# A change to a kernel

A Trainium2 kernel in raw Bass. Each change is traced through the code before it is run; then its result is given, and at the end why.

## The inputs

From the reference program:

~~~python
kernel_name = 'mk_adj_ffn_d2_adj_256_032f1b'
~~~

The reference program's inputs, by name, type and shape:

~~~text
x: float32 [128, 64, 256]
adj: int32 [128, 64, 64]
L0_gnn_W: float32 [256, 256]
L0_gnn_a: float32 [512, 1]
L0_ffn_router_w: float32 [8, 256]
L0_ffn_w1: float32 [8, 256, 256]
L0_ffn_b1: float32 [8, 256]
L0_ffn_w2: float32 [8, 256, 256]
L0_ffn_b2: float32 [8, 256]
L1_gnn_W: float32 [256, 256]
L1_gnn_a: float32 [512, 1]
L1_ffn_Wg: float32 [256, 8]
L1_ffn_bg: float32 [8]
L1_ffn_bias: float32 [8]
L1_ffn_W1: float32 [8, 256, 512]
L1_ffn_b1: float32 [8, 512]
L1_ffn_W2: float32 [8, 512, 256]
L1_ffn_b2: float32 [8, 256]
~~~

## The kernel

This version passes the check below. Parts that the changes do not touch are left out, as marked.

~~~python
import concourse.bass as bass
from concourse import mybir
from contextlib import ExitStack
F32 = mybir.dt.float32
F16 = mybir.dt.float16
BF16 = mybir.dt.bfloat16
I16 = mybir.dt.int16
I32 = mybir.dt.int32
U32 = mybir.dt.uint32
U8 = mybir.dt.uint8
ALU = mybir.AluOpType
ACT = mybir.ActivationFunctionType
AX = mybir.AxisListType
P = 128
GRAPHS = 128
NODES = 64
D = 256
KC = D // P
TOKENS = GRAPHS * NODES
TILES = TOKENS // P
WA = D + 2
GT = 8
GROUPS = TILES // GT
E = 8
TOPK = 2
SLOT = 256
ST = SLOT // P
SU = 4
MIXED = E // 2
PHASES = (1, TOPK)
BIG = [TOKENS * TOPK // SLOT // n for n in PHASES]
RUN = [n + MIXED for n in BIG]
KEYS = [n + ST * MIXED for n in BIG]
SLOTS = [n * m for n, m in zip(PHASES, RUN)]
STILES = [n * ST for n in SLOTS]
TURN = (SU, 2 * SU)
TURNS = [(n - 2) // m for n, m in zip(BIG, TURN)]
SV = SU * ST
AHEAD_G = 12
ROW = 2 * D + TOPK
RING = 2 * SU
EARLY = 7
HID = (256, 512)
NEG_BIG = -9000000000000000.0
EPS = 1e-5
LEAK = 0.2
WSCALE = 64.0
# ... lines 48 to 53 stand in the diff
def at(n):
    return n + AHEAD
def build(nc, x_in, adj, W_gnn, a_gnn, router, gate_b, gate_bias, w1, b1, w2, b2, out):
    ctx = ExitStack()
    with ctx:
        def sb(name, shape, dt=F32):
            return ctx.enter_context(nc.sbuf_tensor(name, shape, dt))
        def sem(name):
            return ctx.enter_context(nc.semaphore(name))
        def sem2(name):
            return [ctx.enter_context(nc.semaphore(f"{name}_{L}")) if single_layer.get(name, L) == L else None for L in range(2)]
        single_layer = {"pool_diag": 0, "pool_rstd": 0, "mask_ready": 0, "scaled": 0, "act_diag": 1, "rstd_ready": 1, "high_ready": 1, "x_plus_y": 0,
                        "combined": 0, "gates_ready": 1, "row_done": 1, "low_mm": 1, "low_done": 1, "squares_done": 1, "mean_ready": 1}
# ... lines 67 to 93 left out
        wg_sb = sb("wg_sb", [P, 2 * KC * WA])
        rt_sb = sb("rt_sb", [P, 2 * KC * E])
        rt_rows = sb("rt_rows", [E, D])
        rt16 = sb("rt16", [P, 2 * KC * 2 * E], F16)
# ... lines 98 to 102 left out
        names = ["mean", "rstd", "nmr", "s1", "s2", "ta", "tb", "tc", "w1", "w2",
                 "m1", "m2", "rk", "lo0", "hi0", "lo1", "hi1", "rs2", "nm2", "var", "sd", "td"]
        col = {n: cols[:, k * TILES:(k + 1) * TILES] for k, n in enumerate(names)}
        pos_both = sb("pos_both", [P, PAIRS], I32)
        pos_i = [pos_both[:, k * TILES:(k + 1) * TILES] for k in range(TOPK)]
        gates = cols[:, names.index("w1") * TILES:(names.index("w1") + TOPK) * TILES]
        gather_row = sb("gather_row", [P, max(STILES)], U32)
        scatter_row = sb("scatter_row", [P, max(STILES)], U32)
        early_row = scatter_row[:, 0:ST * EARLY]
        slot_expert = sb("slot_expert", [1, TOPK * max(KEYS)], I32)
        slot_block = sb("slot_block", [1, TOPK * max(KEYS)], I32)
        ex = sb("ex", [P, TOPK * (12 * E + 1)])
        ex_i = sb("ex_i", [P, TOPK * 3 * E], I32)
# ... lines 116 to 126 left out
        xT = carve(2 * 2 * D, 0)
        Wh = [carve(GT * WA) for _ in range(2)]
# ... lines 129 to 144 left out
        big_a, big_b = ([carve(512) for f in range(TOPK)] for k in range(2))
        eqm, sc, M1, M2 = (carve(256, 9 * 512 if k == 0 else None).bitcast(F16) for k in range(4))
        cmp_t = carve(max(n * m for n, m in zip(PHASES, KEYS)) * E)
        cmp_small = carve(TOPK * E * E)
        msum = carve(256).bitcast(F16)
        past = carve(TOPK * (max(KEYS) + E))
# ... lines 151 to 164 left out
        assert (RING + EARLY) * ST * ROW <= TILES * D
        bank = [ctx.enter_context(nc.psum_tensor(f"bank{k}", [P, 512], F32)) for k in range(8)]
        go = sem("go")
        pool_tick = sem("pool_tick")
        const_pool = sem("const_pool")
        const_ready = sem("const_ready")
        gnn_in = sem2("gnn_in")
        small_in = sem("small_in")
        b2_in = sem("b2_in")
        setup_dve = sem("setup_dve")
        setup_mm = sem("setup_mm")
        x_loaded = [sem(f"x_loaded_{k}") for k in range(4)]
        adj_loaded = [sem(f"adj_loaded_{k}") for k in range(2)]
        x_stored, gates_stored = sem("x_stored"), sem("gates_stored")
        weights_loaded = [sem2(f"weights_loaded_{k}") for k in range(2)]
# ... lines 180 to 189 stand in the diff
        tables_ready, mask_ready, pool_diag, pool_rstd, scaled, split_done, yl_ready = by_pool = [sem2(n) for n in (
            "tables_ready", "mask_ready", "pool_diag", "pool_rstd", "scaled", "split_done", "yl_ready")]
        xT_mm, Wh_mm, E_mm, PT_mm, H_mm, yT_mm, logit_mm, rank_mm, inv_mm, T_mm, h_mm, o_mm, low_mm = by_pe = [sem2(n) for n in (
            "xT_mm", "Wh_mm", "E_mm", "PT_mm", "H_mm", "yT_mm", "logit_mm", "rank_mm", "inv_mm", "T_mm", "h_mm", "o_mm", "low_mm")]
        (act_diag, exp_done, PT_ev, Wh_ev, elu_exp, xT_ev, y_ready, sd_ready, high_ready, e2_ready, h_act, x_plus_y, yT_act, low_done, squares_done) = by_act = [sem2(n) for n in (
            "act_diag", "exp_done", "PT_ev", "Wh_ev", "elu_exp", "xT_ev", "y_ready", "sd_ready",
            "high_ready", "e2_ready", "h_act", "x_plus_y", "yT_act", "low_done", "squares_done")]
        (combined, var_ready, rstd_ready, sm_ready, norm_ready, relu_added, x_done, rs2_ready, hi_ready, yT_ev, gap_ready,
         msum_ready, gates_ready, hot_ready, slots_ready, T_ev, h_high, h_split, o_ev, row_done, mean_ready) = by_dve = [sem2(n) for n in (
            "combined", "var_ready", "rstd_ready", "sm_ready", "norm_ready", "relu_added", "x_done", "rs2_ready", "hi_ready",
            "yT_ev", "gap_ready", "msum_ready", "gates_ready", "hot_ready", "slots_ready", "T_ev", "h_high", "h_split", "o_ev", "row_done", "mean_ready")]
        def credit(eng, sems):
# ... lines 202 to 241 left out
        def one(name, t, n=1):
            return cut(cols, names.index(name) * TILES + t, n)
        def bc(a, n):
            return a.rearrange("p (m one) -> p m one", one=1).to_broadcast([P, a.shape[1], n])
        def rows(a, n):
            return a.rearrange("p (one m) -> p one m", one=1).to_broadcast([P, n, a.shape[1]])
        def w1_at(L, e, hl, kc, fc):
            return cut(WREG, e + ((hl * KC + kc) * HID[L] + fc * P), P)
# ... lines 250 to 255 left out
        def of_slots(eng, table, L, slots, per):
# ... lines 257 to 260 left out
            first = f * KEYS[L] + (BIG[L] + ST * (r - BIG[L]) if mixed[0] else r)
            regs = slot_regs[eng, table.name][:len(slots) + sum(mixed)]
            eng.reg_load(regs, cut(table, first, len(regs)))
            values = iter([eng.snap(r, min_val=0, max_val=(E - 1) * per) for r in regs])
            return [(next(values), next(values)) if m else (next(values),) for m in mixed]
        def phase(s, L, more=0):
            return [(n // RUN[L], n % RUN[L]) for n in range(s, min(s + more, SLOTS[L]))]
        def all_slots(eng, L, table, per, ahead, slot, apart=()):
            def by_number(f, first, last):
                for s in range(f * RUN[L] + first, f * RUN[L] + last, SU):
                    es = of_slots(eng, table, L, phase(s, L, SU + ahead), per)
                    for u in range(SU):
                        slot(s + u, s + u, 0, es[u:u + ahead + 1])
            for f in range(PHASES[L]):
                T = TURN[L]
                begin = 1 if f in apart else 0
                by_number(f, 0, begin * T)
                with eng.Fori(begin, TURNS[L]) as i:
                    es = of_slots(eng, table, L, [(f, i * T + u) for u in range(T + ahead)], per)
                    for u in range(T):
                        slot(f * RUN[L] + i * T + u, f * RUN[L] + u, i, es[u:u + ahead + 1])
                by_number(f, TURNS[L] * T, RUN[L])
        def rows_of():
            return token_rows.rearrange("(t p) c -> p t c", p=P)
        def hot(a, n):
            return a[:, 0:n * BATCH].rearrange("p (c l t) -> p c l t", c=BATCH // 2, t=2)
# ... lines 287 to 292 stand in the diff
        def _(sp):
            sp.sem_inc(go, 1)
            for L in range(2):
                for h in range(4):
                    sp.sem_inc(y_stored[h][L], 16)
            for u in range(SU):
                sp.sem_inc(stored[u], 16)
            def load_gnn(L):
                for c in range(KC):
                    sp.dma_start(wg(L, c, 0, D), W_gnn[L][c * P:(c + 1) * P, :]).then_inc(gnn_in[L], 16)
                sp.dma_start(a_rows[:, L * 2 * D:(L + 1) * 2 * D],
                             a_gnn[L].rearrange("f one -> one f").to_broadcast([P, 2 * D])).then_inc(gnn_in[L], 16)
# ... lines 305 to 328 left out
            sp.dma_start(rt_sb[:, KC * E:2 * KC * E].rearrange("p (k n) -> p k n", k=KC),
                         router[1].rearrange("(k p) n -> p k n", p=P)).then_inc(small_in, 16)
            for k, v in enumerate((gate_b, gate_bias)):
                sp.dma_start(gb_bc[:, k * E:(k + 1) * E],
                             v.rearrange("(one e) -> one e", one=1).to_broadcast([P, E])).then_inc(small_in, 16)
            for L in range(2):
                F = HID[L]
# ... lines 336 to 338 left out
                def fetch_weights(e, k):
                    n = F // P if k else KC
# ... lines 341 to 362 left out
                sp.dma_start(b2_bc[:], b2[L].rearrange("(one e) d -> one (e d)", one=1).to_broadcast([P, E * D])).then_inc(b2_in, 16)
# ... lines 364 to 393 left out
        def _(pool):
# ... lines 395 to 430 left out
            def inverse_root(g):
                v, r, u = (one(n, g * GT, GT) for n in ("var", "rstd", "ta"))
                pool.wait_ge(var_ready[0], at(g + 1))
                for k in range(3):
# ... lines 435 to 440 left out
                    else:
                        ins.then_inc(pool_rstd[0], 1)
            for L in range(2):
                F = HID[L]
# ... lines 445 to 448 left out
                    nc.gpsimd.tensor_scalar(stage, stage, WSCALE, None, ALU.mult).then_inc(scaled[L], 1)
                    loop_wait(pool, scaled[L], at(e * 4 + 2 * k + 1))
                    nc.gpsimd.tensor_copy(hi, stage).then_inc(scaled[L], 1)
                    loop_wait(pool, scaled[L], at(e * 4 + 2 * k + 2))
                    nc.gpsimd.tensor_tensor(lo, stage, hi, ALU.subtract).then_inc(split_done[L], 1)
                def no_edges(g):
                    pool.wait_ge(adj_loaded[g % 2], 16 * (g // 2) + 16)
                    nc.gpsimd.tensor_scalar(no_edge[:, g * 512:(g + 1) * 512], adj_sb[g % 2], 0, None, ALU.is_le).then_inc(mask_ready[L], 1)
                def diagonal(g):
                    pool.wait_ge(Wh_ev[L], at(GT * g + GT))
                    pool.wait_ge(E_mm[L], at(g))
                    nc.gpsimd.tensor_tensor(diag.rearrange("p (t j) -> p t j", t=GT), rows(stacked_id[:], GT),
# ... lines 461 to 476 stand in the diff
                                       allow_small_or_imprecise_dtypes=True).then_inc(tables_ready[L], 1)
                def low_part(e, k):
                    stage, hi, lo = weight_parts(L, e, k)
                    pool.wait_ge(high_ready[L], at(e * 2 + k + 1))
                    nc.gpsimd.tensor_tensor(lo, stage, hi, ALU.subtract).then_inc(split_done[L], 1)
                if L == 0:
                    inverse_root(0)
                    no_edges(0)
                    inverse_root(1)
                    diagonal(0)
                    no_edges(1)
                    later_constants()
# ... lines 489 to 537 left out
                def fetch_early(s):
                    j = s - RUN[1]
                    for a in range(ST):
# ... lines 541 to 543 left out
                        ).then_inc(early_in[j // 4], 16)
# ... lines 545 to 562 left out
                else:
# ... lines 564 to 569 left out
                    for s in range(R, R + EARLY):
# ... lines 571 to 575 left out
                    for s in range(R, 2 * R):
                        scatter(s)
                        if s + EARLY < 2 * R:
                            fetch(s + EARLY)
                        if s + 4 < R + EARLY:
                            fetch(s + 4)
        @block.tensor
        def _(pe):
            credit(pe, by_pe)
            mm = nc.tensor.matmul
            pe.wait_ge(const_ready, 1)
            def column_sums(L):
                pe.wait_ge(gnn_in[L], 48)
                for c in range(KC):
                    last = mm(bank[4][:, 0:D], ones32[:], wg(L, c, 0, D), start=c == 0, stop=c == KC - 1)
                last.then_inc(setup_mm, 1)
            column_sums(0)
            def turn_x(L, n, q):
                if L == 0:
                    c = 2 * n + q // 2
                    pe.wait_ge(x_loaded[c % 4], 16 * (c // 4) + 16)
                else:
                    pe.wait_ge(combined[0], at(GT * n + 2 * q + 2))
                pe.wait_ge(xT_ev[L], at(4 * n + q - 1))
                for a in range(2):
                    for c in range(KC):
                        last = nc.tensor.transpose(bank[q % 2][:, (2 * a + c) * P:(2 * a + c + 1) * P],
                                                   xs(n * GT + 2 * q + a)[:, c * P:(c + 1) * P], ident[:])
                last.then_inc(xT_mm[L], 1)
            def project(L, n, q):
# ... lines 606 to 615 stand in the diff
                pe.wait_ge(sm_ready[L], at(n))
                mm(bank[4][:], same_graph[:], diag, start=True, stop=False)
                mm(bank[4][:].rearrange("p (t j) -> p t j", t=GT), ident[:], bc(s1_up if L else s_of(n, 0), NODES),
                   start=False, stop=True).then_inc(E_mm[L], 1)
            def turn_probs(L, g):
                pe.wait_ge(norm_ready[L], at(g + 1))
                pe.wait_ge(PT_ev[L], at(g))
                for t in range(GT):
                    for r in range(2):
                        pr = slice(r * NODES, (r + 1) * NODES)
                        last = mm(bank[5][pr, t * NODES:(t + 1) * NODES], scores[pr, t * NODES:(t + 1) * NODES],
                                  ident[pr, pr], start=True, stop=True)
                last.then_inc(PT_mm[L], 1)
# ... lines 629 to 634 stand in the diff
                              Wh[g % 2][:, j * WA:j * WA + D], start=True, stop=True)
                last.then_inc(H_mm[L], 1)
            for L in range(2):
                F = HID[L]
                FC = F // P
                turn_x(L, 0, 0)
                turn_x(L, 0, 1)
# ... lines 642 to 649 stand in the diff
                edges(L, 0)
                for g in range(GROUPS):
                    n = g + 1
                    if n < GROUPS:
                        turn_x(L, n, 0)
                        turn_x(L, n, 1)
                        project(L, n, 0)
                        turn_x(L, n, 2)
                        project(L, n, 1)
                        turn_x(L, n, 3)
                    turn_probs(L, g)
                    if L == 0 and g == 3:
                        pe.wait_ge(sm_ready[L], at(g + 1))
                        column_sums(1)
                    if L == 0 and g == 5:
# ... lines 665 to 667 left out
                        for c in range(KC):
                            last = nc.tensor.transpose(bank[4][:, c * E:(c + 1) * E], rt_rows[:, c * P:(c + 1) * P], ident[0:E, 0:E])
                        last.then_inc(setup_mm, 1)
# ... lines 671 to 684 left out
                def turn_tokens(i, q):
                    pe.wait_ge(yl_ready[L], at(i * 8 + q + 1))
                    yT_copied(pe, L, i, q - 2)
                    for j in range(8):
                        last = nc.tensor.transpose(bank[q % 2][:, j * (P // 2):(j + 1) * (P // 2)].bitcast(F16),
                                                   y16[:, (8 * q + j) * P:(8 * q + j + 1) * P], ident16[:])
                    last.then_inc(yT_mm[L], 1)
                def logits(i, q):
                    p = i * 8 + q - 1
                    yT_copied(pe, L, i, q - 1)
                    for a in range(2):
                        for yh, kc in ((0, 0), (1, 0), (1, 1), (0, 1)):
                            n = E if yh else 2 * E
                            b = ((q - 1) % 2 * 8 + 4 * a + yh * KC + kc) * P
                            last = mm(cut(bank[6 + a], p * 2 * E, n), yT[:, b:b + P],
                                      rt16[:, (L * KC + kc) * 2 * E:(L * KC + kc) * 2 * E + n],
                                      start=(yh, kc) == (0, 0), stop=(yh, kc) == (0, 1))
                    last.then_inc(logit_mm[L], 1)
# ... lines 703 to 713 left out
                def low_part(j):
                    stage, hi, _ = weight_parts(1, E // 2 + j // 2, j % 2)
                    pe.wait_ge(high_ready[1], at(E + 1 + j + 1))
                    for h in range(2):
# ... lines 718 to 720 left out
                        mm(bank[(5, 2)[h]][:], ident[:], stage[:, half], start=True, stop=False)
                        mm(bank[(5, 2)[h]][:], minus16[:], hi[:, half], start=False, stop=True).then_inc(low_mm[1], 1)
# ... lines 723 to 726 left out
                for f, picks in enumerate((M1, M2) if L else (msum,)):
                    mm(bank[3 * f][:], before16[:], picks[:, 0:512], start=True, stop=True)
                    last = mm(bank[3 * f + 1][:], ones16[:], picks[:, 0:512], start=True, stop=True)
                last.then_inc(rank_mm[L], 1)
# ... lines 731 to 734 left out
                for g in range(PAIRS // BATCH):
# ... lines 736 to 740 left out
                    for b in range(BATCH):
                        last = mm(bank[2][:, f * nt:f * nt + wide], hot(lane_hot[g % 2], P)[:, b // 2, :, b % 2],
                                  hot(block_hot[g % 2], wide)[:, b // 2, :, b % 2],
                                  start=g % batches == 0 and b == 0, stop=(g + 1) % batches == 0 and b == BATCH - 1)
                    last.then_inc(inv_mm[L], 1)
                def turn_over(s, u, i):
# ... lines 747 to 750 left out
                    elif isinstance(s, int) and RUN[1] <= s < RUN[1] + EARLY:
                        pe.wait_ge(early_in[(s - RUN[1]) // 4], early_from + 16 * ST * min(4, EARLY - (s - RUN[1]) // 4 * 4))
# ... lines 753 to 756 left out
                    for j in range(4):
                        for a in range(ST):
                            last = nc.tensor.transpose(bank[u % 2][:, (j * ST + a) * (P // 2):(j * ST + a + 1) * (P // 2)].bitcast(F16),
                                                       source[a][:, j * P:(j + 1) * P], ident16[:])
                    last.then_inc(T_mm[L], 1)
                def hidden(s, u, e):
                    loop_wait(pe, T_ev[L], at(s + 1))
                    width = SLOT // len(e)
                    for fc in range(FC):
                        for a, ea in enumerate(e):
                            n = 0
                            h0 = (fc % 2) * SLOT + a * width
                            hb = bank[2 + 2 * (u % 2) + fc // 2][:, h0:h0 + width]
                            for kc in range(KC):
                                for wh, yh in ((0, 0), (0, 1), (1, 0)):
                                    tb = ((u % 2) * 4 + yh * KC + kc) * SLOT + a * width
                                    last = mm(hb, w1_at(L, ea, wh, kc, fc), tT[:, tb:tb + width], start=n == 0, stop=n == 3 * KC - 1)
                                    n += 1
                    last.then_inc(h_mm[L], 1)
                def output(s, u, e):
                    pe.wait_ge(h_split[L], at(s + 1))
                    loop_wait(pe, o_ev[L], at(s - 1))
                    ob = [bank[6 + u % 2][:, a * D:(a + 1) * D] for a in range(ST)]
                    hb = (u % 2) * 4 * SLOT
                    for a in range(ST):
                        for fc in range(FC):
                            for n, (hsrc, wh) in enumerate(((hid_hi, 0), (hid_lo, 0), (hid_hi, 1))):
                                h0 = hb + fc * SLOT + a * P
                                last = mm(ob[a], hsrc[:, h0:h0 + P], w2_at(L, e[a % len(e)], wh, fc), start=fc == 0 and n == 0,
                                          stop=fc == FC - 1 and n == 2)
                    last.then_inc(o_mm[L], 1)
# ... lines 788 to 795 left out
                first = of_slots(pe, slot_block, L, phase(0, L, 2), 8 * F)
                turn_over(0, 0, 0)
                hidden(0, 0, first[0])
                turn_over(1, 1, 0)
                turn_over(2, 2, 0)
                hidden(1, 1, first[1])
                all_slots(pe, L, slot_block, 8 * F, 2, slot, (1,))
        @block.scalar
        def _(act):
            credit(act, by_act)
            A = nc.scalar.activation
            def copy_xT(L, n, q):
                act.wait_ge(xT_mm[L], at(4 * n + q + 1))
                act.wait_ge(Wh_mm[L], at(GT * n + 2 * q - 2))
                A(xT[:, (q % 2) * 512:(q % 2 + 1) * 512], bank[q % 2][:], ACT.Copy).then_inc(xT_ev[L], 1)
# ... lines 811 to 820 stand in the diff
                act.wait_ge(E_mm[L], at(n))
                for j in range(GT):
                    A(diag[:, j * NODES:(j + 1) * NODES], stacked_id[:], ACT.Identity, scale=s_of(n, 1)[:, j:j + 1])
                A(s1_up, s_of(n, 0), ACT.Identity, bias=plus_two[:]).then_inc(act_diag[L], 1)
            def squares(g, h):
                act.wait_ge(mean_ready[1], at(2 * g + h + 1))
                act.wait_ge(squares_done[1], at(2 * g + h))
                for t in range(g * GT + 4 * h, g * GT + 4 * h + 4):
                    ins = A(squared[t % 4], xs(t), ACT.Square, bias=one("tb", t), accum_out=one("var", t))
                ins.then_inc(squares_done[1], 1)
            def exponent(L, g):
                act.wait_ge(sm_ready[L], at(g + 1))
                A(scores, scores, ACT.Exp).then_inc(exp_done[L], 1)
            def copy_probs(L, g):
                act.wait_ge(PT_mm[L], at(g + 1))
                act.wait_ge(H_mm[L], at(4 * g))
                for r in range(2):
                    pr = slice(r * NODES, (r + 1) * NODES)
                    ins = A(probsT.rearrange("p (t c) -> p t c", t=GT)[pr, :, r * NODES:(r + 1) * NODES],
                            bank[5][pr, :].rearrange("p (t j) -> p t j", t=GT), ACT.Copy)
                ins.then_inc(PT_ev[L], 1)
            def exp_of_rows(L, g, q):
                act.wait_ge(H_mm[L], at(4 * g + q + 1))
                act.wait_ge(x_done[L], at(4 * g + q - 1))
                A(elu_e[q % 2], bank[6 + q % 2][:], ACT.Exp, bias=plus_one[:]).then_inc(elu_exp[L], 1)
            def high_part(L, e, k):
                stage, hi, _ = weight_parts(L, e, k)
                act.wait_ge(weights_loaded[k][L], e * 16 + 16)
                A(hi, stage, ACT.Copy, scale=WSCALE)
                A(stage, stage, ACT.Copy, scale=WSCALE).then_inc(high_ready[L], 1)
            for L in range(2):
                F = HID[L]
                FC = F // P
                if L == 1:
                    squares(0, 0)
# ... lines 856 to 869 stand in the diff
                    squares(1, 0)
                    squares(1, 1)
                for g in range(GROUPS):
                    n = g + 1
                    if n < GROUPS:
                        copy_xT(L, n, 0)
                        copy_xT(L, n, 1)
                        if L == 0:
                            scale_rows(L, n, 0)
                    exponent(L, g)
                    if L == 1:
                        high_part(L, g // 2, g % 2)
                    if n < GROUPS:
                        if L == 1:
                            scale_rows(L, n, 0)
                        scale_rows(L, n, 1)
                        copy_xT(L, n, 2)
                        scale_rows(L, n, 2)
                        scale_rows(L, n, 3)
                        copy_xT(L, n, 3)
                    copy_probs(L, g)
                    if n < GROUPS:
                        scale_rows(L, n, 4)
                        scale_rows(L, n, 5)
                    exp_of_rows(L, g, 0)
                    if n < GROUPS:
                        scale_rows(L, n, 6)
                        scale_rows(L, n, 7)
# ... lines 898 to 900 left out
                    ahead = L == 1 and g + 2 < GROUPS
                    exp_of_rows(L, g, 2)
                    if ahead:
                        squares(g + 2, 0)
                    exp_of_rows(L, g, 3)
                    if ahead:
                        squares(g + 2, 1)
                act.wait_ge(var_ready[L], at(1 if L else GROUPS + 1))
                A(col["sd"], col["var"], ACT.Sqrt, bias=eps_col[:]).then_inc(sd_ready[L], 1)
                act.wait_ge(rs2_ready[L], at(1))
                def normalise(i, q):
                    p = i * 4 + q
                    loop_wait(act, yl_ready[L], at(p - 3))
                    for a in range(2):
                        t = 2 * p + a
                        b = (2 * q + a) * D
                        ins = A(y32[:, b:b + D], xs(t), ACT.Identity, scale=one("rs2", t), bias=one("nm2", t))
                    ins.then_inc(y_ready[L], 1)
                def copy_yT(i):
# ... lines 920 to 922 left out
                    A(yT[:, 1024:2048], bank[1][:].bitcast(F16), ACT.Copy).then_inc(yT_act[L], 1)
# ... lines 924 to 931 left out
                def copy_low(j):
                    _, _, lo = weight_parts(1, E // 2 + j // 2, j % 2)
                    for h in range(2):
                        act.wait_ge(low_mm[1], at(2 * j + h + 1))
                        A(lo[:, h * 512:(h + 1) * 512], bank[(5, 2)[h]][:], ACT.Copy, scale=WSCALE).then_inc(low_done[1], 1)
                if L == 1:
                    A(minus16[:], ident16[:], ACT.Copy, scale=-1.0 / WSCALE).then_inc(high_ready[1], 1)
                    for j in range(E):
# ... lines 940 to 942 left out
                        A(hi, stage, ACT.Copy, scale=WSCALE).then_inc(high_ready[1], 1)
# ... lines 944 to 947 left out
                A(col["ta"], col["tb"], ACT.Exp).then_inc(e2_ready[L], 1)
                if L == 0:
                    with act.Fori(0, TILES // 8) as i:
                        for v in range(8):
                            t = i * 8 + v
                            ins = A(xs(t), xs(t), ACT.Identity, scale=one("rstd", t), bias=one("nm2", t))
                        ins.then_inc(x_plus_y[L], 1)
                def activate(s, u, e):
# ... lines 956 to 959 left out
                    for fc in range(FC):
                        for a, ea in enumerate(e):
                            h0, b0 = ((u % 2) * 4 + fc) * SLOT + a * width, (fc % 2) * SLOT + a * width
                            ins = A(hid[:, h0:h0 + width], bank[2 + 2 * (u % 2) + fc // 2][:, b0:b0 + width],
# ... lines 964 to 968 left out
                if L == 1:
                    act.wait_ge(gates_ready[1], at(1))
                    with nc.allow_non_contiguous_dma(reason="two gates at the end of each token's row"):
                        act.dma_start(rows_of()[:, :, 2 * D:ROW], gates[:].rearrange("p (t k) -> p t k", k=TOPK)).then_inc(gates_stored, 16)
                act.wait_ge(slots_ready[L], at(1))
                first = of_slots(act, slot_expert, L, phase(0, L, 2), 1)
                for s in range(2):
                    activate(s, s, first[s])
                all_slots(act, L, slot_expert, 1, 2, slot)
        @block.vector
        def _(dve):
# ... lines 980 to 984 left out
            def st(k):
                return stats3[:, :, k:k + 1].rearrange("p t one -> p (t one)")
            def router_setup():
                dve.wait_ge(const_ready, 3)
                dve.wait_ge(setup_mm, 3)
                ch.mark(V.tensor_copy(rt_sb[:, 0:KC * E], bank[4][:, 0:KC * E]))
# ... lines 991 to 998 left out
            def centre_weights(L):
                dve.wait_ge(setup_mm, L + 1)
                for c in range(KC):
                    ch.mark(stt(wg(L, c, 0, D), bank[4][:, 0:D], -1.0 / D, wg(L, c, 0, D), ALU.mult, ALU.add))
                ch.wait()
                for c in range(KC):
                    for j in range(2):
                        ch.mark(stt(junk, wg(L, c, 0, D), 1.0, a_rows[:, (2 * L + j) * D:(2 * L + j + 1) * D], ALU.mult, ALU.mult,
                                    accum_out=wg(L, c, D + j, 1)))
# ... lines 1008 to 1011 left out
            def mean_var(L):
                ch.mark(tt(col["ta"], st(1), st(4), ALU.add))
                ch.mark(tt(col["tb"], st(1), st(4), ALU.subtract))
                ch.mark(tt(col["tc"], st(2), st(5), ALU.add))
                ch.wait()
                ch.mark(ts(col["mean"], col["ta"], 0.5, None, ALU.mult))
                ch.mark(stt(col["td"], col["tb"], 0.25, col["tb"], ALU.mult, ALU.mult))
                ch.wait()
                stt(col["var"], col["tc"], 1.0 / D, col["td"], ALU.mult, ALU.add).then_inc(var_ready[L], 1)
            def rstd_of(L, n, r, m):
                dve.wait_ge(sd_ready[L], at(n))
                ch.mark(V.reciprocal(col[r], col["sd"]))
                ch.wait()
                ch.mark(stt(col[m], col["mean"], -1.0, col[r], ALU.mult, ALU.mult))
                ch.wait()
            def bn(t):
                ch.mark(V.bn_stats(stats[:, t * 6:(t + 1) * 6], xs(t)))
# ... lines 1029 to 1039 stand in the diff
                        ins = stt(xs(t), ring0[:, o:o + D], one(f"w{k + 1}", t), xs(t), ALU.mult, ALU.add,
                                  **(dict(accum_out=one("mean", t)) if k else {}))
                        if k:
                            ins.then_inc(combined[0], 1)
                    if k == 0:
                        ch.mark(ins)
                        ch.wait()
                dve.wait_ge(combined[0], at(t0 + 4))
                ts(one("tb", t0, 4), one("mean", t0, 4), -1.0 / D, None, ALU.mult).then_inc(mean_ready[1], 1)
            def first_stats(L, g, h):
                for t in range(g * GT + 4 * h, g * GT + 4 * h + 4):
                    c = t // 4
                    dve.wait_ge(x_loaded[c % 4], 16 * (c // 4) + 16)
                    bn(t)
            def first_norm(L, g):
                ch.wait()
                b, c, d = (one(n, g * GT, GT) for n in ("tb", "tc", "td"))
                ch.mark(tt(b, cut(st(1), g * GT, GT), cut(st(4), g * GT, GT), ALU.subtract))
                ch.mark(tt(c, cut(st(2), g * GT, GT), cut(st(5), g * GT, GT), ALU.add))
                ch.wait()
                ch.mark(stt(d, b, 0.25, b, ALU.mult, ALU.mult))
                ch.wait()
                v, r = (one(n, g * GT, GT) for n in ("var", "rstd"))
                ch.mark(ts(c, c, 1.0 / D, EPS, ALU.mult, ALU.add))
                ch.wait()
# ... lines 1065 to 1073 stand in the diff
                for k in range(3):
                    ch.wait()
                    ch.mark(tt(u, r_, r_, ALU.mult))
                    ch.wait()
                    ch.mark(stt(u, u, -0.5, v, ALU.mult, ALU.mult))
                    ch.wait()
                    ins = stt(r_, u, 1.5, r_, ALU.add, ALU.mult)
                    if k < 2:
                        ch.mark(ins)
                ins.then_inc(rstd_ready[1], 1)
            def soft(L, g):
                dve.wait_ge(E_mm[L], at(g + 1))
                dve.wait_ge(PT_mm[L], at(g))
                if L == 0:
                    dve.wait_ge(mask_ready[0], at(g + 1))
                ch.mark(stt(scores, no_edge[:, g * 512:(g + 1) * 512], NEG_BIG, bank[4][:], ALU.mult, ALU.add))
# ... lines 1090 to 1092 left out
                    ch.wait()
                s3 = scores.rearrange("p (t j) -> p t j", t=GT)
                ch.mark(V.tensor_reduce(row_max, s3, AX.X, ALU.max))
                ch.wait()
                tt(s3, s3, bc(row_max, NODES), ALU.subtract).then_inc(sm_ready[L], 1)
            def normalise_probs(L, g):
                s3 = scores.rearrange("p (t j) -> p t j", t=GT)
                dve.wait_ge(exp_done[L], at(g + 1))
                ch.mark(V.tensor_reduce(row_sum, s3, AX.X, ALU.add))
                ch.wait()
                ch.mark(V.reciprocal(rinv, row_sum))
                ch.wait()
# ... lines 1105 to 1111 stand in the diff
                dve.wait_ge(elu_exp[L], at(4 * g + q + 1))
                dve.wait_ge(relu_added[L], at(4 * g + q + 1))
                stt(xs(t, 2), elu_e[q % 2], 1.0, xs(t, 2), ALU.min, ALU.add).then_inc(x_done[L], 1)
            def second_stats(L, g):
                dve.wait_ge(x_done[L], at(4 * g + 4))
                for t in range(g * GT, (g + 1) * GT):
                    bn(t)
            for L in range(2):
                F = HID[L]
                FC = F // P
                if L == 1:
                    ch.mark(V.memset(probsT, 0.0))
                for g in range(2):
# ... lines 1125 to 1141 stand in the diff
                        add_exp(L, g - 1, 2 + (L == 0))
                    normalise_probs(L, g)
                    if g and L == 1:
                        add_exp(L, g - 1, 3)
                    if g:
                        second_stats(L, g - 1)
                    if L == 0:
                        if ahead:
                            first_stats(L, g + 2, 0)
                        add_relu(L, g, 0)
                        add_exp(L, g, 0)
                        if ahead:
                            first_stats(L, g + 2, 1)
                        add_relu(L, g, 1)
                        add_exp(L, g, 1)
                        if ahead:
                            first_norm(L, g + 2)
                        if g == 3:
                            centre_weights(1)
                        if g == 5:
                            router_setup()
                        add_relu(L, g, 2)
                        add_exp(L, g, 2)
                    else:
                        if ahead:
                            for h in range(2):
                                add_outputs(g + 2, h)
                        add_relu(L, g, 0)
                        add_relu(L, g, 1)
                        add_exp(L, g, 0)
                        add_relu(L, g, 2)
                        add_exp(L, g, 1)
                add_relu(L, GROUPS - 1, 3)
                if L == 1:
                    add_exp(L, GROUPS - 1, 2)
                add_exp(L, GROUPS - 1, 3)
                second_stats(L, GROUPS - 1)
                ch.wait()
                mean_var(L)
                rstd_of(L, 1, "rs2", "nm2")
                if L == 0:
                    ch.mark(ts(col["rstd"], col["rs2"], 1.0, None, ALU.add))
                    ch.wait()
# ... lines 1185 to 1187 left out
                def cut_tokens(i, q, first):
# ... lines 1189 to 1196 left out
                    if not (first and q < 2) and (q - 2) % 4 != 3:
                        loop_wait(dve, yT_mm[L], at(p - 1))
                        loop_wait(dve, logit_mm[L], at(p - 3))
                        V.tensor_copy(yT[:, v * 1024:(v + 1) * 1024], bank[v][:].bitcast(F16)).then_inc(yT_ev[L], 1)
# ... lines 1201 to 1213 left out
                for a in range(2):
                    ch.mark(ts(by_pair(lg2, a), by_pair(bank[6 + a][:], 1), 1.0 / WSCALE, None, ALU.mult))
                ch.wait()
                for a in range(2):
                    ch.mark(stt(by_pair(lg, a), by_pair(bank[6 + a][:], 0), 1.0 / WSCALE, by_pair(lg2, a), ALU.mult, ALU.add))
# ... lines 1219 to 1247 left out
                def table_of(start, n):
                    return ex[:, TOPK * start:TOPK * start + ph * n]
# ... lines 1250 to 1260 left out
                for f in range(ph):
                    ch.mark(V.tensor_copy(et(big_a[f]), bank[3 * f + 1][:].rearrange("p (t e) -> p e t", e=E)))
# ... lines 1263 to 1266 left out
                count_i, units_i = ex_i[:, 0:ph * E], ex_i[:, TOPK * E:TOPK * E + ph * 2 * E]
                for f in range(ph):
                    ch.mark(ts(of(count_i, f).rearrange("p (e one) -> p e one", one=1), et(big_b[f])[:, :, TILES - 1:TILES],
# ... lines 1270 to 1292 left out
                for f in range(ph):
                    ch.mark(tt(et(big_a[f]), et(big_a[f]), bank[3 * f][:].rearrange("p (t e) -> p e t", e=E), ALU.add))
# ... lines 1295 to 1305 left out
                places = cols[:, names.index("lo0") * TILES:(names.index("lo0") + TOPK) * TILES]
# ... lines 1307 to 1310 left out
                for k in range(TOPK):
# ... lines 1312 to 1327 left out
                def gate_values(w1, w2):
                    dve.wait_ge(e2_ready[L], at(1))
                    ch.mark(ts(col["tc"], col["ta"], 1.0, None, ALU.add))
# ... lines 1331 to 1333 left out
                    return tt(w2, col["ta"], w1, ALU.mult)
                by_gate = gates[:].rearrange("p (t k) -> p k t", k=TOPK)
                dve.wait_ge(tables_ready[L], at(2))
                for g in range(PAIRS // BATCH):
# ... lines 1338 to 1343 left out
                    def numbers(a, first, n):
                        return a[:, 2 * first:2 * (first + n)].rearrange("p (one l t) -> p one l t", one=1, t=2).to_broadcast([P, BATCH // 2, n, 2])
                    def per_pair(a, n):
                        return a.rearrange("p (c one t) -> p c one t", one=1, t=2).to_broadcast([P, BATCH // 2, n, 2])
# ... lines 1348 to 1355 left out
                    elif f == 0:
# ... lines 1357 to 1367 left out
                row0 = lambda a, n: a[0:1, :].rearrange("p (one e) -> p one e", one=1).to_broadcast([1, n, E])
                key = lambda n: slot_key[L][0:1, 0:n].rearrange("p (s one) -> p s one", one=1).to_broadcast([1, n, E])
# ... lines 1370 to 1372 left out
                to_slot, to_small = past[0:1, 0:ph * keys], past[0:1, TOPK * max(KEYS):TOPK * max(KEYS) + ph * E]
# ... lines 1374 to 1399 left out
                codes = bank[2][:, 0:nt * (2 * ph - 1)].bitcast(I32)
                ts(gather_row[:, 0:nt].bitcast(I32), codes[:, 0:nt], 16, TOKENS - 1, ALU.arith_shift_right, ALU.bitwise_and).then_inc(slots_ready[L], 1)
                if L == 1:
                    ts(early_row.bitcast(I32), codes[:, nt:nt + ST * EARLY], 16, TOKENS - 1, ALU.arith_shift_right,
# ... lines 1404 to 1407 left out
                def copy_T(s, u):
                    loop_wait(dve, T_mm[L], at(s + 1))
                    loop_wait(dve, h_mm[L], at(s - 1))
                    V.tensor_copy(tT[:, (u % 2) * 4 * SLOT:(u % 2 + 1) * 4 * SLOT], bank[u % 2][:].bitcast(F16)).then_inc(T_ev[L], 1)
# ... lines 1412 to 1418 left out
                def copy_out(s, u, i, e):
# ... lines 1420 to 1423 left out
                    for a, ea in enumerate(e):
                        o0 = u % SU * ST * D + a * width
                        ins = stt(o_sb[:, o0:o0 + width].rearrange("p (a d) -> p a d", d=D),
                                  bank[6 + u % 2][:, a * width:(a + 1) * width].rearrange("p (a d) -> p a d", d=D), 1.0 / WSCALE,
# ... lines 1428 to 1479 left out
~~~

## The check

Each version is built for the chip and then run in the instruction-level simulator with its race detector on. The run must end, and the outputs must be finite and agree with the reference within bounds. A version can fail by a data race, a semaphore race, a deadlock, NaN or inf, wrong values, a read of memory that it has not written, or a refusal by the build. The simulator fills memory that was never written with NaN and refuses most reads of bytes that still belong to an earlier tile. The race detector takes semaphore waits and drains, with what follows from them, as order. Queue order serves between TensorE's matmuls and transposes, except in the row-tile case below; on another engine it does not order a compute instruction's write after an earlier compute instruction's read, whatever the distance. It also counts as data races, when nothing orders them, two engines on one PSUM bank and 32-partition quadrant, reads included; two matmuls from different row tiles of one tiling mode into one bank and quadrant; and two Pool instructions in which different Q7 cores both read or both write the same 16 partitions, the cores being counted from each operand's start partition. A wait on an engine's compute instruction covers its earlier compute instructions. Most reads of SBUF or PSUM bytes last written under another tensor's name are refused, padding included.

## Change 1, to the kernel above

~~~diff
--- before.py
+++ after.py
@@ -48,6 +48,7 @@
 AHEAD = 16
 PAIRS = TOPK * TILES
 BATCH = 16
+FIRST_BANKS = (2, 3, 5, 6, 7)
 FIRST_CODE = TOKENS
 PLACE_CODE = 1 << 14
 ROOT_GUESS = 0x5F3759DF
@@ -180,10 +181,9 @@
         y_stored = [sem2(f"y_stored_{k}") for k in range(4)]
         gathered = [sem(f"gathered_{k}") for k in range(SU)]
         stored = [sem(f"stored_{k}") for k in range(SU)]
-        y_landed = [sem(f"y_landed_{k}") for k in range(TOPK)]
+        y_gathered = [sem(f"y_gathered_{k}") for k in range(4)]
         rows_in = [sem(f"rows_in_{k}") for k in range(RING)]
-        y_first = [sem(f"y_first_{k}") for k in range(2)]
-        early_in, early_from = y_first[0:(EARLY + 3) // 4], 16 * TOPK * 4
+        early_in, early_from = y_gathered[0:(EARLY + 3) // 4], 16 * TOPK * TILES // 4
         scattered = [sem(f"scattered_{k}") for k in range(RING)]
         row_stored = [(stored[k], 16 + 16 * (SLOTS[0] // SU)) for k in range(SU)] + [(x_loaded[k], 16 * (TILES // 16)) for k in range(RING - SU)]
         own = sem("dve_own")
@@ -287,6 +287,12 @@
         def wg(L, c, start, n):
             o = (L * KC + c) * WA + start
             return wg_sb[:, o:o + n]
+        def bank_of(t):
+            return FIRST_BANKS[t] if t < len(FIRST_BANKS) else 2 + t % 2
+        def Wh_bank(t):
+            return bank[bank_of(t)][:, 0:WA]
+        def bank_free(t):
+            return max((u + 1 for u in range(t) if bank_of(u) == bank_of(t)), default=0)
         def s_of(g, j):
             return Wh[g % 2].rearrange("p (t c) -> p t c", c=WA)[:, :, D + j:D + j + 1].rearrange("p t one -> p (t one)")
         @block.sync
@@ -461,16 +467,14 @@
                                             bc(s_of(g, 1), NODES), ALU.mult).then_inc(pool_diag[L], 1)
                 def gather_outputs(g):
                     for t in range(g * GT, (g + 1) * GT):
-                        if g >= 2 and t % 4 == 0:
-                            pool.wait_ge(combined[0], at(t - 2 * GT + 4))
+                        if t >= 2 * GT and t % 2 == 0:
+                            pool.wait_ge(xT_mm[1], at((t - 2 * GT) // 2 + 1))
                         for k in range(TOPK):
-                            if t > GT:
-                                pool.wait_ge(y_landed[k], 16 * (t - GT))
                             o = (TOPK * (t % (2 * GT)) + k) * D
                             nc.gpsimd.indirect_dma_start(
                                 out=ring0[:, o:o + D], out_offset=None, in_=yslots,
                                 in_offset=bass.IndirectOffsetOnAxis(ap=pos_i[k][:, t:t + 1].bitcast(U32), axis=0)
-                            ).then_inc(y_landed[k] if t >= GT else y_first[t // 4], 16)
+                            ).then_inc(y_gathered[t // 4 % 4], 16)
                 def one_hot_rows():
                     for t_, n in ((lanes, P), (blocks, max(STILES))):
                         nc.gpsimd.iota(t_.rearrange("p (l t) -> p l t", t=2), pattern=[[1, n], [0, 2]], base=0, channel_multiplier=0,
@@ -606,10 +610,11 @@
                 pe.wait_ge(xT_ev[L], at(4 * n + q + 1))
                 for a in range(2):
                     t = GT * n + 2 * q + a
-                    pe.wait_ge(Wh_ev[L], at(t - 1))
+                    if bank_free(t):
+                        pe.wait_ge(Wh_ev[L], at(bank_free(t)))
                     for c in range(KC):
                         b = (q % 2) * 512 + (2 * a + c) * P
-                        last = mm(bank[2 + t % 2][:, 0:WA], xT[:, b:b + P], wg(L, c, 0, WA), start=c == 0, stop=c == KC - 1)
+                        last = mm(Wh_bank(t), xT[:, b:b + P], wg(L, c, 0, WA), start=c == 0, stop=c == KC - 1)
                     last.then_inc(Wh_mm[L], 1)
             def edges(L, n):
                 pe.wait_ge((act_diag if L else pool_diag)[L], at(n + 1))
@@ -629,6 +634,7 @@
             def attend(L, g, q):
                 pe.wait_ge(PT_ev[L], at(g + 1))
                 pe.wait_ge(relu_added[L], at(4 * g + q - 1))
+                pe.wait_ge(elu_exp[L], at(4 * g + q - 1))
                 for a in range(2):
                     j = 2 * q + a
                     last = mm(bank[6 + q % 2][:, a * D:(a + 1) * D], probsT[:, j * P:(j + 1) * P],
@@ -642,8 +648,11 @@
                 pe.wait_ge(setup_dve, L + 1)
                 pe.wait_ge(const_ready, 2)
                 project(L, 0, 0)
-                turn_x(L, 0, 2)
+                if L == 0:
+                    turn_x(L, 0, 2)
                 project(L, 0, 1)
+                if L == 1:
+                    turn_x(L, 0, 2)
                 turn_x(L, 0, 3)
                 project(L, 0, 2)
                 project(L, 0, 3)
@@ -811,10 +820,12 @@
             def scale_rows(L, n, j):
                 t = GT * n + j
                 if j == 0:
-                    act.wait_ge((rstd_ready if L else pool_rstd)[L], at(n + 1))
+                    act.wait_ge((rstd_ready if L else pool_rstd)[L], at(n + 1 + (L == 1 and n > 0)))
                     act.wait_ge(H_mm[L], at(4 * n - 4))
+                if L == 1 and t == 4:
+                    act.wait_ge(rstd_ready[1], at(2))
                 act.wait_ge(Wh_mm[L], at(t + 1))
-                A(Wh[n % 2][:, j * WA:(j + 1) * WA], bank[2 + t % 2][:, 0:WA], ACT.Identity,
+                A(Wh[n % 2][:, j * WA:(j + 1) * WA], Wh_bank(t), ACT.Identity,
                   scale=one("rstd", t), bias=minus_one[:]).then_inc(Wh_ev[L], 1)
             def diagonal(L, n):
                 act.wait_ge(Wh_ev[L], at(GT * n + GT))
@@ -856,14 +867,12 @@
                 copy_xT(L, 0, 0)
                 copy_xT(L, 0, 1)
                 if L == 1:
+                    for j in range(4):
+                        scale_rows(L, 0, j)
                     squares(0, 1)
-                scale_rows(L, 0, 0)
-                scale_rows(L, 0, 1)
                 copy_xT(L, 0, 2)
-                scale_rows(L, 0, 2)
-                scale_rows(L, 0, 3)
                 copy_xT(L, 0, 3)
-                for j in range(4, GT):
+                for j in range(4 * L, GT):
                     scale_rows(L, 0, j)
                 if L == 1:
                     diagonal(L, 0)
@@ -1029,11 +1038,7 @@
             def add_outputs(g, h):
                 t0 = g * GT + 4 * h
                 dve.wait_ge(x_plus_y[0], at(TILES // 8))
-                if g == 0:
-                    dve.wait_ge(y_first[h], 16 * TOPK * 4)
-                else:
-                    for k in range(TOPK):
-                        dve.wait_ge(y_landed[k], 16 * (t0 + 4 - GT))
+                dve.wait_ge(y_gathered[t0 // 4 % 4], 128 * (g // 2 + 1))
                 for k in range(TOPK):
                     for t in range(t0, t0 + 4):
                         o = (TOPK * (t % (2 * GT)) + k) * D
@@ -1065,9 +1070,9 @@
                 ch.mark(tt(v, c, d, ALU.add))
                 ch.wait()
                 ts(r.bitcast(I32), v.bitcast(I32), -0.5, float(ROOT_GUESS), ALU.mult, ALU.add).then_inc(var_ready[0], 1)
-            def first_rstd(g):
-                v, r_, u = (one(n, g * GT, GT) for n in ("var", "rstd", "ta"))
-                dve.wait_ge(squares_done[1], at(2 * g + 2))
+            def first_rstd(first, n):
+                v, r_, u = (one(c, first, n) for c in ("var", "rstd", "ta"))
+                dve.wait_ge(squares_done[1], at((first + n) // 4))
                 ch.mark(ts(v, v, 1.0 / D, EPS, ALU.mult, ALU.add))
                 ch.wait()
                 ch.mark(ts(r_.bitcast(I32), v.bitcast(I32), -0.5, float(ROOT_GUESS), ALU.mult, ALU.add))
@@ -1105,7 +1110,7 @@
                 tt(s3, s3, bc(rinv, NODES), ALU.mult).then_inc(norm_ready[L], 1)
             def add_relu(L, g, q):
                 t = g * GT + 2 * q
-                dve.wait_ge(elu_exp[L], at(4 * g + q + 1))
+                dve.wait_ge(H_mm[L], at(4 * g + q + 1))
                 stt(xs(t, 2), bank[6 + q % 2][:], -1.0, xs(t, 2), ALU.max, ALU.add).then_inc(relu_added[L], 1)
             def add_exp(L, g, q):
                 t = g * GT + 2 * q
@@ -1125,17 +1130,17 @@
                     for h in range(2):
                         if L == 1:
                             add_outputs(g, h)
+                            if g == 0:
+                                first_rstd(4 * h, 4)
                         else:
                             first_stats(L, g, h)
                     if L == 0:
                         first_norm(L, g)
-                    elif g == 0:
-                        first_rstd(0)
                 for g in range(GROUPS):
                     ahead = g + 2 < GROUPS
                     soft(L, g)
                     if L == 1 and g + 1 < GROUPS:
-                        first_rstd(g + 1)
+                        first_rstd((g + 1) * GT, GT)
                     if g:
                         add_relu(L, g - 1, 3)
                     if g:
~~~

### Trace

1. Hunks in order.
- `FIRST_BANKS = (2, 3, 5, 6, 7)`: new constant.
- `y_landed` and `y_first` give way to four `y_gathered`; `early_in` is the first two of them; `early_from` = 16·2·64/4 = 512.
- `bank_of`, `Wh_bank`, `bank_free`: PSUM bank of projection tile t and the `Wh_ev` count that frees it.
- `gather_outputs`: the `ring0` slot wait moves from `combined[0]` to `xT_mm[1]`; the `y_landed` throttle goes; increments go to `y_gathered[t // 4 % 4]`.
- `project`: writes `Wh_bank(t)`, waits `Wh_ev` at `bank_free(t)`.
- `attend`: adds a wait on `elu_exp`; banks 6, 7.
- TensorE opening: for L = 1, `turn_x(L, 0, 2)` moves after `project(L, 0, 1)`.
- `scale_rows`: new `rstd_ready` counts; reads `Wh_bank(t)`.
- ScalarE opening: order of `scale_rows`, `squares`, `copy_xT`.
- `add_outputs`: waits `y_gathered` at 128·(g//2+1).
- `first_rstd(first, n)`: column range and `squares_done` count.
- `add_relu`: waits `H_mm` in place of `elu_exp`; banks 6, 7.
- VectorE opening: `first_rstd` in two halves for group 0.

2. Bank map. Tiles t = 0..4 use banks 2, 3, 5, 6, 7 with `bank_free` 0. Then t = 5 uses bank 3 (free 2), t = 6 bank 2 (free 1), t = 7 bank 3 (free 6), t = 8 bank 2 (free 7), t = 9 bank 3 (free 8), t = 63 bank 3 (free 62). From t = 7 on the count equals the old `t - 1`. WA = 258 fp32 columns fit a bank of 512. Can `turn_probs(L, 0)` write bank 5, or `attend(L, 0, q)` banks 6 and 7, while ScalarE still reads tiles 2, 3, 4? TensorE has by then passed `Wh_ev >= at(6)` at t = 7, which covers the reads of tiles 0..5. That wait closes it. The last layer-0 readers of banks 5 to 7, before layer 1 opens, sit partly in lines left out.

3. Opening for L = 0, deadlock? ScalarE now runs `copy_xT` 0, 1, 2, 3 before any `scale_rows`. `copy_xT(0, 0, 2)` needs `xT_mm` at(3) and `Wh_mm` at(2); `copy_xT(0, 0, 3)` needs `xT_mm` at(4) and `Wh_mm` at(4). TensorE produces those with tiles 0..3, none of which waits on `Wh_ev`; `turn_x` q = 2, 3 wait on `xT_ev` at(1), at(2). The first `Wh_ev` wait is at t = 5, inside `project(0, 0, 2)`, after both copies are free to run. No cycle forms.

4. Opening for L = 1. VectorE: `add_outputs(0, 0)`, `first_rstd(0, 4)` (needs `squares_done` at(1)), `add_outputs(0, 1)`, `first_rstd(4, 4)` (at(2)). ScalarE: `squares(0, 0)`, two copies, `scale_rows` 0..3 (needs `rstd_ready` at(1), `Wh_mm` at(1..4)), `squares(0, 1)`. TensorE gives tiles 0..3 through `project(1, 0, 0)` and `project(1, 0, 1)` before `turn_x(1, 0, 2)`, which needs `combined` at(6). `add_outputs(0, 1)` supplies that and `mean_ready` at(2). `rstd_ready` reads 1 and 2 after the halves and n + 2 after group n, matching `n + 1 + (L == 1 and n > 0)` and the wait at t == 4. `first_rstd(8, 8)` waits at(4) and `first_rstd(56, 8)` at(16), equal to the old 2g + 2. The counts agree.

5. Gather semaphores. A chunk of four tiles issues 8 DMAs, 128 in all. Even groups use semaphores 0 and 1, odd groups 2 and 3. For g = 0 the wait is 128, for g = 3 it is 256, for g = 7 it is 512, which is `early_from`. Can a later chunk's increments meet an earlier wait? At t = 16 Pool waits `xT_mm[1]` at(1); `turn_x(1, 0, 0)` waits `combined` at(2), which VectorE raises after passing `y_gathered[0] >= 128`. At t = 20 Pool waits at(3), hence `combined` at(6), past `y_gathered[1] >= 128`. The same chain frees the ring: t = 16, 17 overwrite the slots of tiles 0, 1, whose k = 1 reads raise `combined` to 2, and a wait on those covers the earlier k = 0 reads. At t = 62 the wait is at(24), group 5, q = 3, `combined` at(48), tiles 46 and 47. The slots are free. The call sites of `gather_outputs` are left out.

6. `attend`. The old `relu_added` wait implied `elu_exp`, since `add_relu` followed it. The new `pe.wait_ge(elu_exp[L], at(4 * g + q - 1))` restores the order of TensorE's write after ScalarE's read of the same bank two steps back: at g = 0, q = 2 it waits at(1), the Exp of q = 0 on bank 6. For q = 0, 1 of g = 0 the values are 15 and 16, no higher than the `relu_added` wait beside them; the body of `credit` is left out. The write side is ordered.

7. `add_relu` against `exp_of_rows`. ScalarE runs `A(elu_e[q % 2], bank[6 + q % 2][:], ACT.Exp, ...)` after `H_mm` at(4g+q+1) and `x_done` at(4g+q-1). VectorE runs `stt(xs(t, 2), bank[6 + q % 2][:], -1.0, ...)`, now after `H_mm` at(4g+q+1) alone. Both read all 128 partitions of one bank. Does anything order the two reads?
- L = 0, g = 0, q = 0, bank 6: VectorE's last wait on ScalarE is `exp_done` at(1) in `normalise_probs`, and `H_mm` at(1) implies `PT_ev` at(1) from `copy_probs`. Both precede `exp_of_rows(0, 0, 0)` on ScalarE. ScalarE's `x_done` wait is at(-1), which names no VectorE instruction. Neither read follows the other.
- q = 1, bank 7: VectorE has passed `elu_exp` at(1) in `add_exp(0, 0, 0)`, which covers the Exp of q = 0 only. ScalarE waits `x_done` at(0). Unordered again.
- g = 3, q = 2, bank 6: ScalarE waits `x_done` at(13), the `add_exp` of q = 0; VectorE has seen `elu_exp` at(14), the Exp of q = 1. The Exp of q = 2 is number 15.
- g = 7, q = 3, bank 7: `elu_exp` at(31) seen, the Exp in question is number 32.

The `elu_exp` wait in `add_exp` comes after `add_relu`, too late to order it. The Trainium skill, "PSUM — Partial Sum Buffer", states that a ScalarE read and a VectorE read on one bank and quadrant collide, raise an error and mostly return wrong data. The check counts that pair as a data race, reads included. The removed wait was the only printed order between them.

8. Weighing. Steps 2 to 6 close on printed lines, with small parts left out, and the gather and `rstd_ready` changes act only in layer 1. The fault of step 7 is a missing order on every schedule and is met in layer 0, group 0, at `add_relu(0, 0, 0)` against `exp_of_rows(0, 0, 0)` on bank 6. The version is expected to build and then stop on a PSUM bank conflict reported as a data race.

Verdict before the run: it fails with a data race (chance of passing: 3 in 100).

### Result

The version failed with a data race.

~~~text
PsumBankConflict: PSUM bank conflict (core 0): Activation READ(bank6) and the earlier DVE READ(bank6) both use PSUM bank 6, partitions 0-31, and nothing orders them: the earlier instruction is DVE instruction #46 and engine Activation is only synchronized with DVE instructions through #41.
Prior Instruction I-22794 : DVE TensorScalarPtr wait:S[H_mm_0]>=17 out=[dt.float32@X_set:[[16384, 128], [1, 512]]] in=[dt.float32@bank6_set:[[512, 128], [1, 512]], -1, dt.float32@X_set:[[16384, 128], [1, 512]]] op0=AluOpType.max reverse0=False op1=AluOpType.add reverse1=False apply_transpose=False is_tensor_scalar_addr=False is_scalar_tensor_tensor=True is_tensor_tensor_scan=False negate_second_output=False  update:S[relu_added_0]++1
Current Instruction I-18882 : ACT Activation wait:S[x_done_0]>=15 out=[dt.float32@arena_set+6688:[[9888, 128], [1, 512]]] in=[dt.float32@bank6_set:[[512, 128], [1, 512]], dt.float32@plus_one_set:[[1, 128], [1, 1]], 1, 0] func=ActivationFunctionType.Exp  update:S[elu_exp_0]++1
~~~

## Trying a fix

Step 7 found this fault. The earlier DVE read, waiting `H_mm_0` >= 17 = at(1), is `add_relu(0, 0, 0)`; the Activation read, waiting `x_done_0` >= 15 = at(-1), is `exp_of_rows(0, 0, 0)`. Both read bank 6, and Activation is synchronized only through DVE #41, not #46. Restoring the removed `elu_exp` wait orders every such pair.

~~~diff
--- before.py
+++ after.py
@@ -1111,5 +1111,5 @@
             def add_relu(L, g, q):
                 t = g * GT + 2 * q
-                dve.wait_ge(H_mm[L], at(4 * g + q + 1))
+                dve.wait_ge(elu_exp[L], at(4 * g + q + 1))
                 stt(xs(t, 2), bank[6 + q % 2][:], -1.0, xs(t, 2), ALU.max, ALU.add).then_inc(relu_added[L], 1)
             def add_exp(L, g, q):
~~~

`exp_of_rows` waits `H_mm` for the same tile pair, so VectorE's read at `elu_exp` at(4g+q+1) follows both the matmul and the Exp, in both layers. No new cycle is likely, as this is the wait of the passing version. The bank map, the split `first_rstd` and `y_gathered` stay. The risk is a second fault in layer 1, likely around the left-out calls of `gather_outputs` or the early fetches; the printed counts hold. Chance of passing: 88 in 100.

The patched version passed the check.

The run confirms that the restored wait orders the two reads and that no second fault shows in the simulator; the patched version was not run on a chip. The patch cures the fault and gives up one part of the change, `add_relu` starting on `H_mm` before the Exp has finished. It leaves the added `elu_exp` wait in `attend` redundant, so that line could go too. The bank map, the gather semaphores and the split `first_rstd` stay.

## Why change 1 failed

The deciding rule comes from the Trainium skill, "PSUM — Partial Sum Buffer": two engines must not touch one bank and quadrant at once, read against read included. Before the change, `dve.wait_ge(elu_exp[L], at(4 * g + q + 1))` in `add_relu` protected these lines, by holding VectorE until the Exp had finished. A chip would be harmed where the reads overlap, with the collision error and wrong data that step 7 describes.

The trace in hindsight. Step 7 decided it, naming the engines, the bank and the group, and it holds. Steps 2, 5 and 6 rested partly on left-out lines: the late layer-0 readers of banks 5 to 7, the call sites of `gather_outputs`, and the body of `credit`. The patched version keeps the bank map, the `y_gathered` waits, the `rstd_ready` counts and the `elu_exp` wait in `attend`, and it passes, which settles those doubts for the simulator only. The trace named no second fault, and none showed.

To carry over. When a wait before a PSUM read is moved from another reader's semaphore to the producing matmul's, check whether the old wait was the only order between two engines reading that bank. Read against read on one bank and quadrant needs an order too.
